# First full version of a graph-network message-passing layer with residual layer norm, written engine by engine with hand-placed semaphores

A Trainium2 kernel in raw Bass, reviewed for correctness before it was run.

## The reference

~~~python
import numpy as np
import jax
import jax.numpy as jnp
def _softmax(x, axis=-1):
    return jax.nn.softmax(x, axis=axis)
def _gelu(x):
    return jax.nn.gelu(x, approximate=True)
def _silu(x):
    return jax.nn.silu(x)
def _sigmoid(x):
    return jax.nn.sigmoid(x)
def _layernorm(x, axis=-1, eps=1e-05):
    m = jnp.mean(x, axis=axis, keepdims=True)
    v = jnp.var(x, axis=axis, keepdims=True)
    return (x - m) / jnp.sqrt(v + eps)
def _scatter_add(tgt, idx, src, axis=0):
    return tgt.at[idx].add(src)
def _segment_sum(src, seg, n):
    return jax.ops.segment_sum(src, seg, n)
kernel_name = 'mk_gnn_resnorm_d1_gnn_r32_992402'
def setup_inputs(seed: int=0):
    np.random.seed(seed)
    _w = jnp.asarray
    def _rec_inputs():
        import jax
        import jax.numpy as jnp
        _gk = jax.random.key(seed)
        x = -0.0005121 + 1.001 * jax.random.normal(jax.random.fold_in(_gk, 1), (50000, 64), jnp.float32)
        src = jax.random.randint(jax.random.fold_in(_gk, 2), (50000,), 0, 50000, jnp.int32)
        dst = jax.random.randint(jax.random.fold_in(_gk, 3), (50000,), 0, 50000, jnp.int32)
        _o = jnp.argsort(dst, stable=True)
        src = src[_o]
        dst = dst[_o]
        edge_attr_64 = -9.77346e-05 + 0.999888 * jax.random.normal(jax.random.fold_in(_gk, 12), (50000, 64), jnp.float32)
        return (x, src, dst, edge_attr_64)
    x, src, dst, edge_attr_64 = _rec_inputs()
    def _L0_gnn_setup():
        import jax, jax.numpy as jnp
        import numpy as np
        N, E, DN, DE, H = (50000, 25000, 64, 64, 128)
        key = jax.random.key(seed)
        ks = jax.random.split(key, 12)
        s = 0.05
        return {'h': jax.random.normal(ks[0], (N, DN), jnp.float32), 'eh': jax.random.normal(ks[1], (E, DE), jnp.float32), 'W_node1': jax.random.normal(ks[2], (DN, H), jnp.float32) * s, 'b_node1': jax.random.normal(ks[3], (H,), jnp.float32) * s, 'W_node2': jax.random.normal(ks[4], (H, H), jnp.float32) * s, 'W_edge1': jax.random.normal(ks[5], (DE, H), jnp.float32) * s, 'b_edge1': jax.random.normal(ks[6], (H,), jnp.float32) * s, 'W_edge2': jax.random.normal(ks[7], (H, H), jnp.float32) * s, 'W_comb': jax.random.normal(ks[8], (H, DN), jnp.float32) * s, 'W_ue': jax.random.normal(ks[9], (DN, DE), jnp.float32) * s, 'src': jax.random.randint(ks[10], (E,), 0, N, jnp.int32), 'dst': jax.random.randint(ks[11], (E,), 0, N, jnp.int32)}
    _L0_gnn_all = _L0_gnn_setup()
    _L0_gnn_in = {k: v for k, v in _L0_gnn_all.items() if k in ('W_node1', 'b_node1', 'W_node2', 'W_edge1', 'b_edge1', 'W_edge2', 'W_comb', 'W_ue')}
    del _L0_gnn_all
    return {'x': x, 'src': src, 'dst': dst, 'edge_attr_64': edge_attr_64, 'L0_gnn_W_node1': _L0_gnn_in['W_node1'], 'L0_gnn_b_node1': _L0_gnn_in['b_node1'], 'L0_gnn_W_node2': _L0_gnn_in['W_node2'], 'L0_gnn_W_edge1': _L0_gnn_in['W_edge1'], 'L0_gnn_b_edge1': _L0_gnn_in['b_edge1'], 'L0_gnn_W_edge2': _L0_gnn_in['W_edge2'], 'L0_gnn_W_comb': _L0_gnn_in['W_comb'], 'L0_gnn_W_ue': _L0_gnn_in['W_ue']}
def reference(x, src, dst, edge_attr_64, L0_gnn_W_node1, L0_gnn_b_node1, L0_gnn_W_node2, L0_gnn_W_edge1, L0_gnn_b_edge1, L0_gnn_W_edge2, L0_gnn_W_comb, L0_gnn_W_ue):
    import jax
    import jax.numpy as jnp
    def _L0_gnn_ref(h, eh, W_node1, b_node1, W_node2, W_edge1, b_edge1, W_edge2, W_comb, W_ue, src, dst):
        import jax, jax.numpy as jnp
        import numpy as np
        N, E, DN, DE, H = (50000, 25000, 64, 64, 128)
        hs = h[src]
        hd = h[dst]
        eh_new = 0.8 * eh + 0.2 * (hs * hd @ W_ue)
        m1 = jax.nn.relu(hs @ W_node1 + b_node1) @ W_node2
        m2 = jax.nn.relu(eh_new @ W_edge1 + b_edge1) @ W_edge2
        m = jnp.tanh(m1 * m2 @ W_comb)
        agg = jax.ops.segment_sum(m, dst, num_segments=h.shape[0])
        return agg + h
    x = _layernorm(x + _L0_gnn_ref(x, edge_attr_64, L0_gnn_W_node1, L0_gnn_b_node1, L0_gnn_W_node2, L0_gnn_W_edge1, L0_gnn_b_edge1, L0_gnn_W_edge2, L0_gnn_W_comb, L0_gnn_W_ue, src, dst), axis=-1)
    return x
_drawn_inputs = setup_inputs
def setup_inputs(seed=0):
    import zlib
    import numpy as np
    out = dict(_drawn_inputs(seed))
    spreads = {}
    factors = {'edge_attr_64': 8.0,
     'L0_gnn_W_node1': 8.0,
     'L0_gnn_b_node1': 8.0,
     'L0_gnn_W_node2': 8.0,
     'L0_gnn_W_edge1': 8.0,
     'L0_gnn_b_edge1': 8.0,
     'L0_gnn_W_edge2': 8.0,
     'L0_gnn_W_comb': 8.0,
     'L0_gnn_W_ue': 8.0}
    for name, (base, spread) in spreads.items():
        noise = np.random.default_rng([zlib.crc32(name.encode()), seed]).standard_normal(out[name].shape)
        drawn = base * np.exp(spread * noise) if base else spread * noise
        out[name] = jnp.asarray(drawn.astype(out[name].dtype))
    for name, factor in factors.items():
        out[name] = (out[name] * factor).astype(out[name].dtype)
    return out
~~~

## The kernel

A first version; none has passed the check yet.

The kernel gathers source and destination rows for 512 edges at a time and transposes them on the tensor engine. It runs both edge and node MLPs feature-major, with W_ue folded into W_edge1, and turns the result into edge messages. Edges of one 128-row tile that share a destination are summed by an equality-matrix matmul, and one accumulating scatter per tile adds the totals into a DRAM table preset to 2x. Repeated destinations are sent to spare rows past N so that each scatter has unique indices. A pipelined layer norm over 17 chunks finishes the output.

~~~python
from contextlib import ExitStack
import concourse.bass as bass
from concourse import mybir
P = 128
F32 = mybir.dt.float32
I32 = mybir.dt.int32
ALU = mybir.AluOpType
ACT = mybir.ActivationFunctionType
AX_X = mybir.AxisListType.X
TPG = 4
NB = 2
LN_BLOCKS = 23
def gnn_kernel(nc, x, src, dst, eh, w_n1, b_n1, w_n2, w_e1, b_e1, w_e2, w_comb, w_ue, out):
    N, D = x.shape
    E = src.shape[0]
    H = w_n1.shape[1]
    G = -(-E // (P * TPG))
    T = G * TPG
    GE = P * TPG
    FULL_T = E // P
    TAIL_E = E - FULL_T * P
    CH = -(-T // P)
    TAIL_T = T - (CH - 1) * P
    B = -(-N // P)
    TAIL_N = N - (B - 1) * P
    LC = B // LN_BLOCKS
    assert LC * LN_BLOCKS == B and G % NB == 0 and D == 64 and H == P
    LW = LN_BLOCKS * D
    with ExitStack() as ctx:
        def sb(name, shape, dt=F32):
            return ctx.enter_context(nc.sbuf_tensor(name, shape, dt))
        def ps(name, shape, dt=F32):
            return ctx.enter_context(nc.psum_tensor(name, shape, dt))
        def sem(name):
            return ctx.enter_context(nc.semaphore(name))
        dst_rows = nc.dram_tensor("dst_rows", (T, P), F32, kind="Internal").ap()
        sums = nc.dram_tensor("node_sums", (N + P, D), F32, kind="Internal").ap()
        ident = sb("ident", [P, P])
        lower = sb("lower", [P, P])
        w1 = sb("w1", [D, H])
        w2 = sb("w2", [H, H])
        we = sb("we", [P, H])
        we1_low = sb("we1_low", [D, H])
        we2 = sb("we2", [H, H])
        wc = sb("wc", [H, D])
        wue = sb("wue", [D, D])
        wueT = sb("wueT", [D, D])
        b1 = sb("b1", [H, 1])
        be1 = sb("be1", [H, 1])
        eps = sb("eps", [P, 1])
        raw = sb("raw", [P, 2, CH, P], I32)
        rawf = sb("rawf", [P, 2, CH, P])
        idx = sb("idx", [P, G, 2 * TPG], I32)
        dstf = sb("dstf", [P, T])
        spare = sb("spare", [P, T])
        idx_now = sb("idx_now", [P, NB, 2 * TPG], I32)
        nodes = sb("nodes", [P, B * D])
        xin = sb("xin", [P, NB, TPG, 2 * D])
        hd = sb("hd", [P, NB, TPG, D])
        dst_all = sb("dst_all", [P, NB, GE])
        hsT = sb("hsT", [D, GE])
        peT = sb("peT", [P, GE])
        r1 = sb("r1", [H, GE])
        r2 = sb("r2", [H, GE])
        m1 = sb("m1", [H, GE])
        m12 = sb("m12", [H, GE])
        msg = sb("msg", [P, TPG, D])
        same = sb("same", [P, 2, TPG, P])
        junk = sb("junk", [P, P])
        earlier = sb("earlier", [P, TPG])
        dup = sb("dup", [P, TPG])
        moved = sb("moved", [P, TPG])
        put_at = sb("put_at", [P, 2, TPG], I32)
        tot = sb("tot", [P, 2, TPG, D])
        sq = sb("sq", [P, 2, LW])
        mean = sb("mean", [P, 2, LN_BLOCKS])
        nmean = sb("nmean", [P, 2, LN_BLOCKS])
        ssq = sb("ssq", [P, 2, LN_BLOCKS])
        std = sb("std", [P, 2, LN_BLOCKS])
        rstd = sb("rstd", [P, 2, LN_BLOCKS])
        psT = ps("psT", [P, GE])
        psH = ps("psH", [P, GE])
        psA = ps("psA", [P, GE])
        psB = ps("psB", [P, GE])
        psC = ps("psC", [P, GE])
        psD = ps("psD", [P, GE])
        psE = ps("psE", [P, GE])
        psS = ps("psS", [P, GE])
        s_const = sem("constants_made")
        s_w = sem("weights_loaded")
        s_pad = sem("index_pads_set")
        s_raw = sem("raw_indices_loaded")
        s_rawf = sem("raw_indices_float")
        s_dstrow = sem("dst_rows_stored")
        s_idxT = sem("indices_transposed")
        s_idx = sem("indices_ready")
        s_wueT = sem("wue_transposed")
        s_wueTs = sem("wue_copied")
        s_fold = sem("fold_multiplied")
        s_we = sem("edge_weights_ready")
        s_xl = [sem(f"x_loaded{i}") for i in range(2)]
        s_lastz = sem("last_block_cleared")
        s_two = sem("nodes_doubled")
        s_init = sem("sums_initialised")
        s_back = sem("sums_back")
        s_gath = [sem(f"rows_gathered{b}") for b in range(NB)]
        s_eh = [sem(f"edges_loaded{b}") for b in range(NB)]
        s_dstb = [sem(f"dst_broadcast{b}") for b in range(NB)]
        s_idxn = sem("idx_now_ready")
        s_T = sem("transposes_done")
        s_H = sem("hd_transposed")
        s_hsT = sem("hsT_ready")
        s_ehT = sem("ehT_ready")
        s_prod = sem("product_ready")
        s_A = sem("node1_done")
        s_B = sem("node2_done")
        s_C = sem("edge1_done")
        s_D = sem("edge2_done")
        s_E = sem("comb_done")
        s_S = sem("tile_sums_done")
        s_r1 = sem("relu_node_ready")
        s_r2 = sem("relu_edge_ready")
        s_m1 = sem("m1_copied")
        s_m12 = sem("m12_ready")
        s_msg = sem("messages_ready")
        s_same = sem("same_ready")
        s_tot = sem("totals_ready")
        s_put = sem("put_at_ready")
        s_v = sem("vector_chain")
        s_sc = [sem(f"scattered{b}") for b in range(2)]
        s_scq = sem("scatter_tile")
        s_ln = sem("norm_chain")
        s_cent = sem("centred")
        s_sq = sem("squared")
        s_ssq = sem("squares_summed")
        s_std = sem("std_ready")
        s_norm = sem("normalised")
        s_out = sem("stored")
        block = ctx.enter_context(nc.Block())
        def x_chunk(c):
            return x[c * LN_BLOCKS * P:(c + 1) * LN_BLOCKS * P, :].rearrange("(b p) d -> p b d", p=P)
        def node_chunk(c):
            return nodes[:, c * LW:(c + 1) * LW].rearrange("p (b d) -> p b d", d=D)
        N_FULL = (LN_BLOCKS - 1) * P
        LAST = (LC - 1) * LN_BLOCKS * P
        def move_last(eng, dram, to_dram, s):
            a = dram[LAST:LAST + N_FULL, :].rearrange("(b p) d -> p b d", p=P)
            sa = nodes[:, (LC - 1) * LW:(LC - 1) * LW + (LN_BLOCKS - 1) * D].rearrange("p (b d) -> p b d", d=D)
            t = dram[LAST + N_FULL:N, :]
            st = nodes[0:TAIL_N, (B - 1) * D:B * D]
            for u, v in ((a, sa), (t, st)):
                if to_dram:
                    eng.dma_start(u, v).then_inc(s, 16)
                else:
                    eng.dma_start(v, u).then_inc(s, 16)
        @block.sync
        def _(sp):
            sp.wait_ge(s_pad, 1)
            for k, a in enumerate((src, dst)):
                sp.dma_start(raw[:, k, 0:CH - 1, :], a[0:(CH - 1) * P * P].rearrange("(c t p) -> t c p", t=P, p=P)).then_inc(s_raw, 16)
                n_rows = FULL_T - (CH - 1) * P
                sp.dma_start(raw[0:n_rows, k, CH - 1, :], a[(CH - 1) * P * P:FULL_T * P].rearrange("(t p) -> t p", p=P)).then_inc(s_raw, 16)
                sp.dma_start(raw[n_rows:n_rows + 1, k, CH - 1, 0:TAIL_E], a[FULL_T * P:E].rearrange("(t p) -> t p", t=1)).then_inc(s_raw, 16)
            for t, a in ((w1, w_n1), (w2, w_n2), (we[D:P, :], w_e1), (we1_low, w_e1), (we2, w_e2), (wc, w_comb), (wue, w_ue),
                         (b1, b_n1.rearrange("(h a) -> h a", a=1)), (be1, b_e1.rearrange("(h a) -> h a", a=1))):
                sp.dma_start(t[:, :] if t is not we else t, a).then_inc(s_w, 16)
            sp.wait_ge(s_rawf, 1)
            sp.dma_start(dst_rows[0:(CH - 1) * P, :].rearrange("(c t) p -> t c p", t=P), rawf[:, 1, 0:CH - 1, :]).then_inc(s_dstrow, 16)
            sp.dma_start(dst_rows[(CH - 1) * P:T, :], rawf[0:TAIL_T, 1, CH - 1, :]).then_inc(s_dstrow, 16)
            sp.wait_ge(s_dstrow, 32)
            def load(g, b, prior, tail=0):
                if prior is not None:
                    sp.wait_ge(s_T, prior)
                    sp.wait_ge(s_put, prior)
                if tail:
                    sp.dma_start(xin[:, b, 0:tail - 1, D:2 * D], eh[g * GE:g * GE + (tail - 1) * P, :].rearrange("(j p) d -> p j d", p=P)).then_inc(s_eh[b], 16)
                    sp.dma_start(xin[0:TAIL_E, b, tail - 1, D:2 * D], eh[g * GE + (tail - 1) * P:E, :]).then_inc(s_eh[b], 16)
                else:
                    sp.dma_start(xin[:, b, :, D:2 * D], eh[bass.ds(g * GE, GE), :].rearrange("(j p) d -> p j d", p=P)).then_inc(s_eh[b], 16)
                rows = dst_rows.rearrange("(g j) p -> g (j p)", j=TPG)
                sp.dma_start(dst_all[:, b, :], rows[bass.ds(g, 1), :].partition_broadcast(P)[:, 0, :] if False else rows[bass.ds(g, 1), :].to_broadcast([P, GE])).then_inc(s_dstb[b], 16)
            for b in range(NB):
                load(b, b, None)
            for c in range(LC - 1):
                if c >= 2:
                    sp.wait_ge(s_two, c - 1)
                sp.dma_start(node_chunk(c), x_chunk(c)).then_inc(s_xl[c % 2], 16)
            sp.wait_ge(s_lastz, 1)
            sp.wait_ge(s_two, LC - 2)
            move_last(sp, x, False, s_xl[(LC - 1) % 2])
            for c in range(LC - 1):
                sp.wait_ge(s_two, c + 1)
                sp.dma_start(sums[c * LN_BLOCKS * P:(c + 1) * LN_BLOCKS * P, :].rearrange("(b p) d -> p b d", p=P), node_chunk(c)).then_inc(s_init, 16)
            sp.wait_ge(s_two, LC)
            move_last(sp, sums, True, s_init)
            with sp.Fori(NB, G - NB, NB) as g0:
                for b in range(NB):
                    load(g0 + b, b, g0 + (b - NB + 1))
            for b in range(NB):
                g = G - NB + b
                load(g, b, g - NB + 1, 0 if b < NB - 1 else FULL_T - (G - 1) * TPG + 1)
            sp.wait_ge(s_sc[0], 16 * TPG * (G // 2))
            sp.wait_ge(s_sc[1], 16 * TPG * (G // 2))
            for c in range(LC - 1):
                sp.dma_start(node_chunk(c), sums[c * LN_BLOCKS * P:(c + 1) * LN_BLOCKS * P, :].rearrange("(b p) d -> p b d", p=P)).then_inc(s_back, 16)
            move_last(sp, sums, False, s_back)
            for c in range(LC - 1):
                sp.wait_ge(s_norm, c + 1)
                sp.dma_start(out[c * LN_BLOCKS * P:(c + 1) * LN_BLOCKS * P, :].rearrange("(b p) d -> p b d", p=P), node_chunk(c)).then_inc(s_out, 16)
            sp.wait_ge(s_norm, LC)
            move_last(sp, out, True, s_out)
            sp.wait_ge(s_out, 16 * (LC + 1))
        @block.gpsimd
        def _(pool):
            nc.gpsimd.memset(ident[:], 0.0).then_inc(s_const, 1)
            nc.gpsimd.memset(lower[:], 1.0).then_inc(s_const, 1)
            nc.gpsimd.memset(eps[:], 1e-5).then_inc(s_const, 1)
            nc.gpsimd.iota(spare[:], pattern=[[0, T]], base=N, channel_multiplier=1, allow_small_or_imprecise_dtypes=True).then_inc(s_const, 1)
            pool.wait_ge(s_const, 4)
            nc.gpsimd.affine_select(out=ident[:], in_=ident[:], compare_op=ALU.not_equal, fill=1.0, base=0,
                                    pattern=[[-1, P]], channel_multiplier=1).then_inc(s_const, 1)
            nc.gpsimd.affine_select(out=lower[:], in_=lower[:], compare_op=ALU.is_gt, fill=0.0, base=0,
                                    pattern=[[-1, P]], channel_multiplier=1).then_inc(s_const, 1)
            waited = pool.alloc_register("waited")
            pool.reg_mov(waited, 0)
            def settled():
                pool.reg_add(waited, waited, 1)
            def gather(g, b, prior):
                pool.wait_ge(s_idxn, g + 1)
                if prior is not None:
                    pool.wait_ge(s_H, prior)
                settled()
                for j in range(TPG):
                    nc.gpsimd.indirect_dma_start(out=xin[:, b, j, 0:D], out_offset=None, in_=x[:, :],
                                                 in_offset=bass.IndirectOffsetOnAxis(ap=idx_now[:, b, j:j + 1], axis=0)).then_inc(s_gath[b], 16)
                    nc.gpsimd.indirect_dma_start(out=hd[:, b, j, :], out_offset=None, in_=x[:, :],
                                                 in_offset=bass.IndirectOffsetOnAxis(ap=idx_now[:, b, TPG + j:TPG + j + 1], axis=0)).then_inc(s_gath[b], 16)
            def scatter(g, b, first):
                pool.wait_ge(s_tot, g + 1)
                pool.wait_ge(s_put, g + 1)
                for j in range(TPG):
                    if not (first and j == 0):
                        pool.wait_ge(s_scq, 16 * (g * TPG + j))
                    settled()
                    nc.gpsimd.indirect_dma_start(out=sums[:, :], out_offset=bass.IndirectOffsetOnAxis(ap=put_at[:, b, j:j + 1], axis=0),
                                                 in_=tot[:, b, j, :], in_offset=None, compute_op=ALU.add).then_inc(s_scq, 16)
            for b in range(NB):
                gather(b, b, None)
            pool.wait_ge(s_init, 16 * (LC + 1))
            for b in range(NB):
                scatter(b, b, b == 0)
                gather(b + NB, b, b + 1)
            with pool.Fori(NB, G - NB, NB) as g0:
                for b in range(NB):
                    scatter(g0 + b, b, False)
                    gather(g0 + (b + NB), b, g0 + (b + 1))
            for b in range(NB):
                scatter(G - NB + b, b, False)
            pool.wait_ge(s_scq, 16 * T)
            pool.sem_inc(s_sc[0], 16 * TPG * (G // 2))
            pool.sem_inc(s_sc[1], 16 * TPG * (G // 2))
        @block.tensor
        def _(pe):
            pe.wait_ge(s_const, 6)
            pe.wait_ge(s_w, 16 * 9)
            nc.tensor.transpose(psA[0:D, 0:D], wue[:, :], ident[0:D, 0:D]).then_inc(s_wueT, 1)
            pe.wait_ge(s_wueTs, 1)
            nc.tensor.matmul(psB[0:D, 0:H], wueT[:, :], we1_low[:, :], start=True, stop=True).then_inc(s_fold, 1)
            pe.wait_ge(s_rawf, 1)
            for k, bank in ((0, psC), (1, psD)):
                for c in range(CH):
                    n = P if c < CH - 1 else TAIL_T
                    mm = nc.tensor.transpose(bank[:, c * P:c * P + n], rawf[0:n, k, c, :], ident[0:n, 0:n])
            mm.then_inc(s_idxT, 1)
            pe.wait_ge(s_we, 2)
            pe.wait_ge(s_idx, 3)
            def turn(g, b):
                n = g // NB + 1 if isinstance(g, int) else None
                return n
            def transposes(g, b, round_, prior, tail=False):
                pe.wait_ge(s_eh[b], 16 * round_ + (16 if tail else 0))
                pe.wait_ge(s_gath[b], 16 * 2 * TPG * round_)
                for j in range(TPG):
                    mm = nc.tensor.transpose(psT[:, j * P:(j + 1) * P], xin[:, b, j, :], ident[:, :])
                mm.then_inc(s_T, 1)
                for j in range(TPG):
                    mm = nc.tensor.transpose(psH[0:D, j * P:(j + 1) * P], hd[:, b, j, :], ident[:, :])
                mm.then_inc(s_H, 1)
            def comb(g):
                pe.wait_ge(s_m12, g + 1)
                for j in range(TPG):
                    mm = nc.tensor.matmul(psE[:, j * D:(j + 1) * D], m12[:, j * P:(j + 1) * P], wc[:, :], start=True, stop=True)
                mm.then_inc(s_E, 1)
            def tile_sums(g, b, first=False):
                pe.wait_ge(s_same, g + 1)
                pe.wait_ge(s_msg, g + 1)
                if not first:
                    pe.wait_ge(s_tot, g)
                for j in range(TPG):
                    mm = nc.tensor.matmul(psS[:, j * D:(j + 1) * D], same[:, b, j, :], msg[:, j, :], start=True, stop=True)
                mm.then_inc(s_S, 1)
            def step(g, b, nxt_round, first=False, last=False, tail=False):
                pe.wait_ge(s_hsT, g + 1)
                nc.tensor.matmul(psA[:, :], w1[:, :], hsT[:, :], start=True, stop=True).then_inc(s_A, 1)
                if not first:
                    comb(g - 1)
                pe.wait_ge(s_ehT, g + 1)
                pe.wait_ge(s_prod, g + 1)
                nc.tensor.matmul(psC[:, :], we[:, :], peT[:, :], start=True, stop=True).then_inc(s_C, 1)
                if not first:
                    tile_sums(g - 1, (b + 1) % NB, first="g1" if False else False) if not (isinstance(g, int) and g == 1) else tile_sums(0, 0, True)
                if not last:
                    transposes(g + 1, (b + 1) % NB, nxt_round, None, tail)
                pe.wait_ge(s_r1, g + 1)
                nc.tensor.matmul(psB[:, :], w2[:, :], r1[:, :], start=True, stop=True).then_inc(s_B, 1)
                pe.wait_ge(s_r2, g + 1)
                nc.tensor.matmul(psD[:, :], we2[:, :], r2[:, :], start=True, stop=True).then_inc(s_D, 1)
            transposes(0, 0, 1, None)
            step(0, 0, 1, first=True)
            step(1, 1, 2)
            with pe.Fori(1, G // NB - 1) as k:
                step(k * NB, 0, k + 1)
                step(k * NB + 1, 1, k + 2)
            step(G - 2, 0, G // NB, tail=True)
            step(G - 1, 1, None, last=True)
            comb(G - 1)
            tile_sums(G - 1, 1)
        @block.scalar
        def _(act):
            act.wait_ge(s_wueT, 1)
            nc.scalar.activation(wueT[:, :], psA[0:D, 0:D], ACT.Copy).then_inc(s_wueTs, 1)
            act.wait_ge(s_fold, 1)
            nc.scalar.activation(we[0:D, :], psB[0:D, 0:H], ACT.Copy, scale=0.2).then_inc(s_we, 1)
            act.wait_ge(s_w, 16 * 9)
            nc.scalar.activation(we[D:P, :], we[D:P, :], ACT.Copy, scale=0.8).then_inc(s_we, 1)
            def evacuate(g):
                act.wait_ge(s_T, g + 1)
                nc.scalar.activation(hsT[:, :], psT[0:D, :], ACT.Copy).then_inc(s_hsT, 1)
                nc.scalar.activation(peT[D:P, :], psT[D:P, :], ACT.Copy).then_inc(s_ehT, 1)
            def tanh(g):
                act.wait_ge(s_E, g + 1)
                nc.scalar.activation(msg[:, :, :].rearrange("p j d -> p (j d)"), psE[:, 0:TPG * D], ACT.Tanh).then_inc(s_msg, 1)
            def step(g, first=False, last=False):
                act.wait_ge(s_A, g + 1)
                nc.scalar.activation(r1[:, :], psA[:, :], ACT.Relu, bias=b1[:, 0:1]).then_inc(s_r1, 1)
                if not first:
                    tanh(g - 1)
                act.wait_ge(s_C, g + 1)
                nc.scalar.activation(r2[:, :], psC[:, :], ACT.Relu, bias=be1[:, 0:1]).then_inc(s_r2, 1)
                if not last:
                    evacuate(g + 1)
                act.wait_ge(s_B, g + 1)
                nc.scalar.activation(m1[:, :], psB[:, :], ACT.Copy).then_inc(s_m1, 1)
            for c in range(LC):
                act.wait_ge(s_xl[c % 2], 16 * (c // 2 + 1) + (16 if c == LC - 1 else 0))
                nc.scalar.activation(nodes[:, c * LW:(c + 1) * LW], nodes[:, c * LW:(c + 1) * LW], ACT.Copy, scale=2.0).then_inc(s_two, 1)
            evacuate(0)
            step(0, first=True)
            with act.Fori(1, G - 1) as g:
                step(g)
            step(G - 1, last=True)
            tanh(G - 1)
            for c in range(LC + 1):
                if c < LC:
                    act.wait_ge(s_cent, c + 1)
                    if c >= 2:
                        act.wait_ge(s_ssq, c - 1)
                    nc.scalar.activation(sq[:, c % 2, :], nodes[:, c * LW:(c + 1) * LW], ACT.Square).then_inc(s_sq, 1)
                if c >= 1:
                    act.wait_ge(s_ssq, c)
                    nc.scalar.activation(std[:, (c - 1) % 2, :], ssq[:, (c - 1) % 2, :], ACT.Sqrt, bias=eps[:, 0:1], scale=1.0 / D).then_inc(s_std, 1)
        @block.vector
        def _(dve):
            chain = [0]
            def link(ins):
                chain[0] += 1
                ins.then_inc(s_v, 1)
                dve.wait_ge(s_v, chain[0])
            nc.vector.memset(nodes[:, (B - 1) * D:B * D], 0.0).then_inc(s_lastz, 1)
            link(nc.vector.memset(raw[:, 0, CH - 1, :], 0))
            nc.vector.memset(raw[:, 1, CH - 1, :], N).then_inc(s_pad, 1)
            dve.wait_ge(s_raw, 16 * 6)
            dve.wait_ge(s_pad, 1)
            nc.vector.tensor_copy(rawf[:, :, :, :].rearrange("p k c t -> p (k c t)"), raw[:, :, :, :].rearrange("p k c t -> p (k c t)")).then_inc(s_rawf, 1)
            dve.wait_ge(s_idxT, 1)
            idx4 = idx[:, :, :]
            nc.vector.tensor_copy(idx4[:, :, 0:TPG], psC[:, 0:T].rearrange("p (g j) -> p g j", j=TPG)).then_inc(s_idx, 1)
            nc.vector.tensor_scalar(idx4[:, :, TPG:2 * TPG], psD[:, 0:T].rearrange("p (g j) -> p g j", j=TPG), float(N - 1), None, ALU.min).then_inc(s_idx, 1)
            nc.vector.tensor_copy(dstf[:, :], psD[:, 0:T]).then_inc(s_idx, 1)
            dve.wait_ge(s_idx, 3)
            dve.wait_ge(s_const, 6)
            link(nc.vector.tensor_tensor(spare[:, :], spare[:, :], dstf[:, :], ALU.subtract))
            def indices(g, b, prior):
                if prior is not None:
                    dve.wait_ge(s_gath[b], prior)
                nc.vector.tensor_copy(idx_now[:, b, :].rearrange("p (a j) -> p a j", a=1), idx[:, bass.ds(g, 1), :]).then_inc(s_idxn, 1)
            def product(g):
                dve.wait_ge(s_H, g + 1)
                dve.wait_ge(s_hsT, g + 1)
                nc.vector.tensor_tensor(peT[0:D, :], psH[0:D, :], hsT[:, :], ALU.mult).then_inc(s_prod, 1)
            VC = 3
            V0 = chain[0]
            def equal_dst(g, b, round_, prior):
                dve.wait_ge(s_dstb[b], 16 * round_)
                for j in range(TPG):
                    i = nc.vector.tensor_scalar(same[:, b, j, :], dst_all[:, b, j * P:(j + 1) * P],
                                            dstf[:, bass.ds(g * TPG + j, 1)], None, ALU.is_equal)
                i.then_inc(s_same, 1)
                dve.wait_ge(s_same, g + 1)
                for j in range(TPG):
                    i = nc.vector.tensor_tensor_reduce(junk[:, :], same[:, b, j, :], lower[:, :], 1.0, 0.0, ALU.mult, ALU.add, earlier[:, j:j + 1])
                i.then_inc(s_v, 1)
                dve.wait_ge(s_v, g * VC + (V0 + 1))
                nc.vector.tensor_scalar(dup[:, :], earlier[:, :], 1.0, None, ALU.min).then_inc(s_v, 1)
                dve.wait_ge(s_v, g * VC + (V0 + 2))
                nc.vector.tensor_tensor(moved[:, :], dup[:, :], spare[:, bass.ds(g * TPG, TPG)], ALU.mult).then_inc(s_v, 1)
                dve.wait_ge(s_v, g * VC + (V0 + 3))
                if prior is not None:
                    dve.wait_ge(s_scq, prior * (16 * TPG))
                nc.vector.tensor_tensor(put_at[:, b, :], moved[:, :], dstf[:, bass.ds(g * TPG, TPG)], ALU.add).then_inc(s_put, 1)
            def totals(g, b, prior):
                dve.wait_ge(s_S, g + 1)
                if prior is not None:
                    dve.wait_ge(s_scq, prior * (16 * TPG))
                nc.vector.tensor_copy(tot[:, b, :, :].rearrange("p j d -> p (j d)"), psS[:, 0:TPG * D]).then_inc(s_tot, 1)
            def step(g, b, round_, first=False, last=False, peeled=False):
                pr = None if peeled else g - (NB - 1)
                if not last:
                    indices(g + NB, b, round_ * (16 * 2 * TPG)) if not last else None
                equal_dst(g, b, round_, pr)
                if not first:
                    totals(g - 1, (b + 1) % NB, None if (peeled) else g - NB)
                product(g + 1)
                dve.wait_ge(s_D, g + 1)
                dve.wait_ge(s_m1, g + 1)
                nc.vector.tensor_tensor(m12[:, :], psD[:, :], m1[:, :], ALU.mult).then_inc(s_m12, 1)
            def step_end(g, b, round_, more):
                equal_dst(g, b, round_, g - (NB - 1))
                totals(g - 1, (b + 1) % NB, g - NB)
                if more:
                    product(g + 1)
                dve.wait_ge(s_D, g + 1)
                dve.wait_ge(s_m1, g + 1)
                nc.vector.tensor_tensor(m12[:, :], psD[:, :], m1[:, :], ALU.mult).then_inc(s_m12, 1)
            for b in range(NB):
                indices(b, b, None)
            product(0)
            step(0, 0, 1, first=True, peeled=True)
            step(1, 1, 1, peeled=True)
            with dve.Fori(1, G // NB - 1) as k:
                step(k * NB, 0, k + 1)
                step(k * NB + 1, 1, k + 1)
            step_end(G - 2, 0, G // NB, True)
            step_end(G - 1, 1, G // NB, False)
            totals(G - 1, 1, G - NB)
            dve.wait_ge(s_back, 16 * (LC + 1))
            def scale_out(c):
                dve.wait_ge(s_std, c + 1)
                nc.vector.reciprocal(rstd[:, c % 2, :], std[:, c % 2, :]).then_inc(s_ln, 1)
                ln[0] += 1
                dve.wait_ge(s_ln, ln[0])
                nc.vector.tensor_tensor(node_chunk(c), node_chunk(c), rstd[:, c % 2, :].rearrange("p (b a) -> p b a", a=1).to_broadcast([P, LN_BLOCKS, D]), ALU.mult).then_inc(s_norm, 1)
            ln = [0]
            for c in range(LC + 1):
                if c < LC:
                    nc.vector.tensor_reduce(mean[:, c % 2, :], node_chunk(c), AX_X, ALU.add).then_inc(s_ln, 1)
                    ln[0] += 1
                    dve.wait_ge(s_ln, ln[0])
                    nc.vector.tensor_scalar(nmean[:, c % 2, :], mean[:, c % 2, :], 1.0 / D, None, ALU.mult).then_inc(s_ln, 1)
                    ln[0] += 1
                    dve.wait_ge(s_ln, ln[0])
                    nc.vector.tensor_tensor(node_chunk(c), node_chunk(c), nmean[:, c % 2, :].rearrange("p (b a) -> p b a", a=1).to_broadcast([P, LN_BLOCKS, D]), ALU.subtract).then_inc(s_cent, 1)
                if c >= 1:
                    scale_out(c - 1)
                if c < LC:
                    dve.wait_ge(s_sq, c + 1)
                    if c >= 2:
                        dve.wait_ge(s_std, c - 1)
                    nc.vector.tensor_reduce(ssq[:, c % 2, :], sq[:, c % 2, :].rearrange("p (b d) -> p b d", d=D), AX_X, ALU.add).then_inc(s_ssq, 1)
_INS = ['x', 'src', 'dst', 'edge_attr_64', 'L0_gnn_W_node1', 'L0_gnn_b_node1', 'L0_gnn_W_node2', 'L0_gnn_W_edge1',
        'L0_gnn_b_edge1', 'L0_gnn_W_edge2', 'L0_gnn_W_comb', 'L0_gnn_W_ue']
def kernel(**inputs):
    import numpy as _np
    import concourse.bacc as _bacc
    from concourse import mybir as _mybir
    from concourse.bass_utils import run_bass_kernel_spmd as _run
    nc = _bacc.Bacc("TRN2", target_bir_lowering=False, num_devices=1)
    arrays, args = {}, []
    for name in _INS:
        a = _np.ascontiguousarray(inputs[name])
        arrays[f"in_{name}_dram"] = a
        args.append(nc.dram_tensor(f"in_{name}_dram", a.shape, _mybir.dt.from_np(a.dtype), kind="ExternalInput").ap())
    args.append(nc.dram_tensor("out_dram", (50000, 64), _mybir.dt.float32, kind="ExternalOutput").ap())
    gnn_kernel(nc, *args)
    r = _run(nc, [arrays], core_ids=[0])
    return r.results[0]["out_dram"]
~~~

## The check

The check is the build for the chip, then a run in the instruction-level simulator with its race detector on. The run must end, and the outputs must be finite and agree with the reference within bounds. The ways it can end:

A. it passes
B. a data race: two accesses to the same memory (SBUF, PSUM or DRAM) that nothing orders, a PSUM bank conflict among them
C. a semaphore race: a wait that different increments can meet, or an increment or clear that is not ordered with a wait and can change what the wait sees
D. deadlock or hang: instructions wait on each other for ever, whether the build finds the cycle, the simulator stops, or the run times out
E. NaN or inf turns up in an output or on the way
F. wrong values: finite, but they differ from the reference by more than the check allows
G. a read of memory that was never written or still holds another tile's data, or an access out of bounds
H. the build refuses the kernel: no space, an operand or instruction that the hardware rules do not allow, or a check of the builder such as low-precision accumulation
I. the chip stops the program with an error

## The review, before the run

**Sizes.** G=98, T=392, FULL_T=390, TAIL_E=80, CH=4, TAIL_T=8, B=391, LC=17. SBUF use is about 162 KB per partition, of which `nodes` takes 100 KB. The eight PSUM tensors are one bank each. About 55 semaphores are used.

**Least trusted: the spare rows of `sums`.** The table has N+128 rows, but initialisation stops at N (`t = dram[LAST + N_FULL:N, :]`). Repeated destinations go to N+p and the first pad goes to N. Those scatters use `compute_op=ALU.add`, so they read rows nobody wrote. In the simulator these become NaN from the first tile that holds a repeat. The read-back covers only rows below N, so no NaN reaches `nodes` or `out`. It fails only if the simulator objects to a NaN or unwritten DRAM operand inside an accumulating DMA.

**Scatter.** Within a tile only the first edge of a destination keeps its row; the rest go to distinct N+p. Partition 0 can never be a repeat, so row N is not hit twice. Tiles are serialised by `pool.wait_ge(s_scq, 16 * (g * TPG + j))`, which covers destinations that span tiles. The largest index is 50127, inside 50128 rows.

**DMA semaphores.**
- `s_gath[b]`: 8 DMAs per round against waits of 128*round. The next round needs `s_H` and `s_idxn`, so PE and DVE are both past their waits.
- `s_eh[b]`: the next load waits for `s_T`. The tail's two DMAs match 16*49+16.
- `s_dstb[b]`: the next load waits for `s_put`.
- `s_xl[0]`: 8 chunks plus two pieces make 160, which is the wait at c=16.
- `s_init`, `s_back` and `s_out`: 18 DMAs each, waited for in full.

**Buffer reuse across trips.**
- `put_at`: group g waits for `s_scq` at 64*(g-1), so scatter g-2 has finished.
- `tot`: group g-1 waits for 64*(g-2), so group g-3 has finished.
- `same`: DVE saw `s_S` for g-2 in the previous step's `totals`.
- `hsT` and `peT`: `evacuate(g+1)` follows `s_C`, which follows `s_prod`.
- `r1`: ACT waits for `s_B`. `r2`, `m1`, `m12` and `msg` are ordered through comb, `s_m12` and `s_E`.

**PSUM.** Each bank's next write follows a wait on its reader: psT on `s_hsT`/`s_ehT`, psH on `s_prod`, psA on `s_r1`, psC on `s_r2`, psB and psD on `s_m12`, psE on `s_msg`, psS on `s_tot`. Set-up use of psA to psD ends at `s_we` 2 and `s_idx` 3. Column slices sharing a bank each use `start=True` without accumulating, which the Trainium skill's PSUM page permits because only the written-bits are cleared. No DVE instruction takes two PSUM inputs.

**Deadlock.** The tightest ring is DVE step g: `totals(g-1)`, scatter g-1, gather g+1, `transposes(g+1)`, `product(g+1)`. PE issues `tile_sums(g-1)` before `transposes(g+1)`, and DVE issues `totals` before `product`, so it turns. The peeled groups 0, 1, 96 and 97 close too. Layer norm at c needs std c-1, which ACT can make before DVE reaches ssq c.

**Same-engine order.** DVE read-after-write pairs wait on semaphores such as `s_v`, `s_same` or `s_ln`. The chain arithmetic is right: V0=2 and three increments per group. `junk` is overwritten by adjacent instructions without a wait; it is never read and the queue is in order.

**Layouts and uninitialised reads.** Index pads are set before the loads (`s_pad`). The tail's unloaded eh slots hold finite data from group 95, and their messages go only to spare rows. `nodes[80:128]` of the last block is zero. Destination gather indices are clamped to N-1.

**Numerics.** The folded weights equal the reference algebra. Indices below 2^24 are exact in fp32. The tanh argument is large, so fp32 reordering touches few elements. Variance is computed on centred data.

**Builder.** Register-valued waits, a dynamic `[P,1]` scalar (`dstf[:, bass.ds(g * TPG + j, 1)]`), positional `tensor_tensor_reduce` arguments and `sem_inc` of 3136 are the places a refusal could come from.

Chances: A 0.44, B 0.07, C 0.02, D 0.03, E 0.20, F 0.04, G 0.06, H 0.13, I 0.01.

Forecast: A.

## The result

The version failed with a data race.

~~~text
RaceCondition: Single-core race (core 0)
WRITE(junk) without proper synchronization with prior op WRITE(junk) which is DVE instruction #17, but this WRITE is only synchronized with DVE instructions through #16.
Prior Instruction I-1028 : DVE TENSOR_TENSOR_REDUCE wait:S[same_ready]>=1 out=[dt.float32@junk_set:[[128, 128], [1, 128]], dt.float32@earlier_set:[[4, 128], [1, 1]]] in=[dt.float32@same_set:[[1024, 128], [1, 128]], dt.float32@lower_set:[[128, 128], [1, 128]], 0, 1] isa_opcode=174 verify=True op_name=TENSOR_TENSOR_REDUCE rd1_en=True subdim=0 shape=CustomDveShape.TTSS imm2=0.0 row=1 perf_max=0 stateful=False 
Current Instruction I-1029 : DVE TENSOR_TENSOR_REDUCE out=[dt.float32@junk_set:[[128, 128], [1, 128]], dt.float32@earlier_set+1:[[4, 128], [1, 1]]] in=[dt.float32@same_set+128:[[1024, 128], [1, 128]], dt.float32@lower_set:[[128, 128], [1, 128]], 0, 1] isa_opcode=174 verify=True op_name=TENSOR_TENSOR_REDUCE rd1_en=True subdim=0 shape=CustomDveShape.TTSS imm2=0.0 row=1 perf_max=0 stateful=False 
~~~

## The repair

A later version passed the same check. Against the failing version:

~~~diff
--- before.py
+++ after.py
@@ -66,7 +66,7 @@
         m12 = sb("m12", [H, GE])
         msg = sb("msg", [P, TPG, D])
         same = sb("same", [P, 2, TPG, P])
-        junk = sb("junk", [P, P])
+        junk = sb("junk", [P, TPG, P])
         earlier = sb("earlier", [P, TPG])
         dup = sb("dup", [P, TPG])
         moved = sb("moved", [P, TPG])
@@ -221,27 +221,36 @@
                                     pattern=[[-1, P]], channel_multiplier=1).then_inc(s_const, 1)
             nc.gpsimd.affine_select(out=lower[:], in_=lower[:], compare_op=ALU.is_gt, fill=0.0, base=0,
                                     pattern=[[-1, P]], channel_multiplier=1).then_inc(s_const, 1)
-            waited = pool.alloc_register("waited")
-            pool.reg_mov(waited, 0)
+            counts = [pool.alloc_register(f"count{i}") for i in range(2 + TPG)]
+            def held(i, value):
+                if isinstance(value, int):
+                    return value
+                pool.reg_mov(counts[i], value)
+                return counts[i]
             def settled():
-                pool.reg_add(waited, waited, 1)
+                pool.wait_ge(s_const, 6)
             def gather(g, b, prior):
-                pool.wait_ge(s_idxn, g + 1)
+                turn = held(0, g + 1)
+                prior = None if prior is None else held(1, prior)
+                settled()
+                pool.wait_ge(s_idxn, turn)
                 if prior is not None:
                     pool.wait_ge(s_H, prior)
-                settled()
                 for j in range(TPG):
                     nc.gpsimd.indirect_dma_start(out=xin[:, b, j, 0:D], out_offset=None, in_=x[:, :],
                                                  in_offset=bass.IndirectOffsetOnAxis(ap=idx_now[:, b, j:j + 1], axis=0)).then_inc(s_gath[b], 16)
                     nc.gpsimd.indirect_dma_start(out=hd[:, b, j, :], out_offset=None, in_=x[:, :],
                                                  in_offset=bass.IndirectOffsetOnAxis(ap=idx_now[:, b, TPG + j:TPG + j + 1], axis=0)).then_inc(s_gath[b], 16)
             def scatter(g, b, first):
-                pool.wait_ge(s_tot, g + 1)
-                pool.wait_ge(s_put, g + 1)
-                for j in range(TPG):
-                    if not (first and j == 0):
-                        pool.wait_ge(s_scq, 16 * (g * TPG + j))
+                turn = held(0, g + 1)
+                landed = [None if first and j == 0 else held(2 + j, g * (16 * TPG) + 16 * j) for j in range(TPG)]
+                for j in range(TPG):
                     settled()
+                    if j == 0:
+                        pool.wait_ge(s_tot, turn)
+                        pool.wait_ge(s_put, turn)
+                    if landed[j] is not None:
+                        pool.wait_ge(s_scq, landed[j])
                     nc.gpsimd.indirect_dma_start(out=sums[:, :], out_offset=bass.IndirectOffsetOnAxis(ap=put_at[:, b, j:j + 1], axis=0),
                                                  in_=tot[:, b, j, :], in_offset=None, compute_op=ALU.add).then_inc(s_scq, 16)
             for b in range(NB):
@@ -408,7 +417,7 @@
                 i.then_inc(s_same, 1)
                 dve.wait_ge(s_same, g + 1)
                 for j in range(TPG):
-                    i = nc.vector.tensor_tensor_reduce(junk[:, :], same[:, b, j, :], lower[:, :], 1.0, 0.0, ALU.mult, ALU.add, earlier[:, j:j + 1])
+                    i = nc.vector.tensor_tensor_reduce(junk[:, j, :], same[:, b, j, :], lower[:, :], 1.0, 0.0, ALU.mult, ALU.add, earlier[:, j:j + 1])
                 i.then_inc(s_v, 1)
                 dve.wait_ge(s_v, g * VC + (V0 + 1))
                 nc.vector.tensor_scalar(dup[:, :], earlier[:, :], 1.0, None, ALU.min).then_inc(s_v, 1)
~~~

## Which parts matter

Each of these was run through the same check:

- only the part of the repair at lines 69 to 69 (from `junk = sb("junk", [P, P])`) of the failing version: was refused by the build ("AssertionError: custom_op TENSOR_TENSOR_REDUCE: free size mismatch: AP[0] has 128 elements per partition, AP[1] has 512 elements per partition /   line 372, in gnn_kernel: @block.vector /   line 448, in _: step(0, 0, 1, first=True, peeled=True)")
- only the part of the repair at lines 224 to 232 (from `waited = pool.alloc_register("waited")`) of the failing version: failed with a data race, as before
- only the part of the repair at lines 411 to 411 (from `i = nc.vector.tensor_tensor_reduce(junk[:, :], same[:, b, j, :], lower`) of the failing version: was refused by the build ("IndexError: too many indices for AP: access pattern is 2-dimensional, but 3 were indexed /   line 372, in gnn_kernel: @block.vector /   line 448, in _: step(0, 0, 1, first=True, peeled=True)")
- the repair without its part at lines 69 to 69 (from `junk = sb("junk", [P, P])`) of the failing version: was refused by the build ("IndexError: too many indices for AP: access pattern is 2-dimensional, but 3 were indexed /   line 381, in gnn_kernel: @block.vector /   line 457, in _: step(0, 0, 1, first=True, peeled=True)")
- the repair without its part at lines 239 to 245 (from `pool.wait_ge(s_tot, g + 1)`) of the failing version: passed the check
- the repair without its part at lines 411 to 411 (from `i = nc.vector.tensor_tensor_reduce(junk[:, :], same[:, b, j, :], lower`) of the failing version: was refused by the build ("AssertionError: custom_op TENSOR_TENSOR_REDUCE: free size mismatch: AP[0] has 128 elements per partition, AP[1] has 512 elements per partition /   line 381, in gnn_kernel: @block.vector /   line 457, in _: step(0, 0, 1, first=True, peeled=True)")

## Why

**The fault.** The scratch tile is one 128-column buffer, `junk = sb("junk", [P, P])`. In `equal_dst`, four reduces in a row write all of it:

`i = nc.vector.tensor_tensor_reduce(junk[:, :], same[:, b, j, :], lower[:, :], 1.0, 0.0, ALU.mult, ALU.add, earlier[:, j:j + 1])`

The inputs `same[:, b, j, :]` and the accumulator columns `earlier[:, j:j + 1]` differ from one j to the next. The full-width output does not. Only the last reduce increments a semaphore (`i.then_inc(s_v, 1)` stands after the loop), and no wait stands between the four. Nothing therefore tells VectorE that reduce j has completed before reduce j+1 writes the same bytes.

**The arithmetic of the message.** Counting VectorE's data instructions in code order, without waits:

- Set-up gives eight: three memsets, the `rawf` copy, three index conversions and the `spare` subtraction.
- `indices(0)`, `indices(1)` and `product(0)` are 9 to 11.
- The `indices` call inside `step(0, ...)` is 12.
- The four `is_equal` operations of group 0 are 13 to 16, and the last of them increments `s_same`.

`dve.wait_ge(s_same, g + 1)` then covers everything through 16. The reduce for j=0 is 17 and carries that wait, `S[same_ready]>=1`. The reduce for j=1 is the current instruction: its operands are `earlier_set+1` and `same_set+128`. It has no wait of its own, so it is synchronised only through 16 while it overwrites what 17 wrote. That is the reported pair, at the first group's second tile. By the same reading j=2 and j=3 have the same defect; the run stopped before reporting them.

**What removes it.** Two lines act together: `junk = sb("junk", [P, TPG, P])` and the output `junk[:, j, :]`. Each reduce now has its own 128 columns, so no two of the four share bytes. Reuse by the next group is ordered by `dve.wait_ge(s_v, g * VC + (V0 + 1))`. The increment sits on the last reduce, and the tool counts synchronisation through an instruction number, so it covers the three before it.

This cures the hazard rather than hiding it: the unordered overlap no longer exists. No wait is added between the four reduces, and none is needed there, since their writes to `junk` share no bytes.

**What the partial runs decide.** Either `junk` line alone is refused by the build, because the tile's shape and its indexing must change together. The full repair without either one is refused too. The GpSimd rewrite at lines 224 to 232, which drops the `waited` counter, changes `settled()` and holds wait values in registers, leaves the same race when applied alone. The rewrite of `scatter` at lines 239 to 245 is not needed, since the repair without it passed.

**Not settled.** The two `junk` lines by themselves, with all GpSimd code as it was, were not run. They remove the reported race. Whether the old `waited` register or the wait expressions in `gather` would then cause another failure is not shown. A wait after each reduce, on its own increment and with `VC` adjusted, is another possible repair; not run.

## On a chip

By the code, the overlap cannot change a result: `junk` is never read, and each reduce's useful output goes to its own column of `earlier`. The Trainium skill's page "VectorE: DVE Perf Modes" measures stale same-engine read-after-write without a semaphore, but nothing shown measures two unordered writes, so harm on a chip is not shown and the demonstrated objection is the checker's.

## The review in hindsight

The review found the exact place and dismissed it: "`junk` is overwritten by adjacent instructions without a wait; it is never read and the queue is in order." It assumed that in-order issue on one engine orders two writes, and that a tile nobody reads is exempt. Neither was checked against the detector, which, as its message shows, asks that a prior write be synchronised before another write to the same bytes, on one engine too.

The code gave the clue. `link` waits after its own VectorE instructions, and `equal_dst` waits on `s_v` between dependent steps, so at those places the kernel does not rely on queue order. The review's same-engine pass named waits for "DVE read-after-write pairs"; for the `junk` writes it named none and fell back on queue order. Listing the outputs of the four reduces would have shown `earlier` split by j and `junk` not, with the only increment after the loop. Race was given 0.07.

The place it trusted least, the spare rows of `sums` from N on that no DMA initialises, did not stop the check: the repaired version leaves that initialisation unchanged and passed.

## What to carry to other kernels

When a loop issues several instructions on one engine with a single increment after the last, list every output of each trip, including mandatory outputs that are thrown away. An output that is not sliced by the loop index is an unordered write-after-write to check; here the race detector reported one between two VectorE instructions, though nothing reads the bytes. Give the scratch one slice per trip, changing the allocation and the indexing together, and check that the next round's reuse of each slice is ordered; or put a wait on the earlier trip's own completion increment between the trips.
